# A change to a kernel

A Trainium2 kernel in Tile. Each change is traced through the code before it is run; then its result is given, and at the end why.

## The inputs

From the reference program:

~~~python
kernel_name = 'mk_adj_resnorm_d2_adj_512_b98d68'
def setup_inputs(seed: int = 0):
    np.random.seed(seed)
    _w = jnp.asarray
    def _rec_inputs():
        import jax
        import jax.numpy as jnp
        _gk = jax.random.key(seed)
        x = -0.0002928 + 1 * jax.random.normal(jax.random.fold_in(_gk, 1), (32, 512, 512), jnp.float32)
        _a = jax.random.bernoulli(jax.random.fold_in(_gk, 2), 0.0625, (512, 512))
        _a = jnp.logical_or(_a, jnp.swapaxes(_a, -1, -2))
        _a = jnp.logical_or(_a, jnp.eye(512, dtype=bool))
        _af = _a.astype(jnp.float32)
        adj = _af
        return x, adj
    x, adj = _rec_inputs()
    def _L0_gnn_setup():
        import jax, jax.numpy as jnp
        import numpy as np
        B, N, D = (4, 2048, 512)
        H, HD = (8, 64)
        key = jax.random.key(seed)
        ks = jax.random.split(key, 6)
        x = jax.random.normal(ks[0], (B, N, D), dtype=jnp.float32)
        adj = (jax.random.uniform(ks[1], (N, N)) < 0.1).astype(jnp.float32)
        adj = jnp.maximum(adj, jnp.eye(N, dtype=jnp.float32))
        s = 0.02
        Wq = jax.random.normal(ks[2], (D, H * HD), dtype=jnp.float32) * s
        Wk = jax.random.normal(ks[3], (D, H * HD), dtype=jnp.float32) * s
        Wv = jax.random.normal(ks[4], (D, H * HD), dtype=jnp.float32) * s
        bq = jnp.zeros((H * HD,), dtype=jnp.float32)
        bk = jnp.zeros((H * HD,), dtype=jnp.float32)
        bv = jnp.zeros((H * HD,), dtype=jnp.float32)
        return {'x': x, 'adj': adj, 'Wq': Wq, 'bq': bq, 'Wk': Wk, 'bk': bk, 'Wv': Wv, 'bv': bv}
    _L0_gnn_all = _L0_gnn_setup()
    _L0_gnn_in = {k: v for k, v in _L0_gnn_all.items() if k in ('Wq', 'bq', 'Wk', 'bk', 'Wv', 'bv', )}
    del _L0_gnn_all
    def _L1_gnn_setup():
        import jax, jax.numpy as jnp
        import numpy as np
        B, N, D, O = (8, 4096, 512, 512)
        key = jax.random.key(seed)
        k1, k2, k3, k4 = jax.random.split(key, 4)
        x = jax.random.normal(k1, (B, N, D), dtype=jnp.float32)
        adj = jax.random.uniform(k2, (N, N), dtype=jnp.float32)
        weight = jax.random.normal(k3, (D, O), dtype=jnp.float32) * 0.02
        bias = jax.random.normal(k4, (O,), dtype=jnp.float32) * 0.02
        return {'x': x, 'adj': adj, 'weight': weight, 'bias': bias}
    _L1_gnn_all = _L1_gnn_setup()
    _L1_gnn_in = {k: v for k, v in _L1_gnn_all.items() if k in ('weight', 'bias', )}
    del _L1_gnn_all
    return {
        "x": x,
        "adj": adj,
        "L0_gnn_Wq": _L0_gnn_in["Wq"],
        "L0_gnn_bq": _L0_gnn_in["bq"],
        "L0_gnn_Wk": _L0_gnn_in["Wk"],
        "L0_gnn_bk": _L0_gnn_in["bk"],
        "L0_gnn_Wv": _L0_gnn_in["Wv"],
        "L0_gnn_bv": _L0_gnn_in["bv"],
        "L1_gnn_weight": _L1_gnn_in["weight"],
        "L1_gnn_bias": _L1_gnn_in["bias"],
    }
~~~

## The kernel

This version passes the check below. Parts that the changes do not touch are left out, as marked.

~~~python
from contextlib import ExitStack
import concourse.bass as bass
import concourse.tile as tile
from concourse import mybir
from concourse.masks import make_identity
from concourse._compat import with_exitstack
FP = mybir.dt.float32
FR = mybir.dt.float32r
I32 = mybir.dt.int32
U8 = mybir.dt.uint8
AF = mybir.ActivationFunctionType
ALU = mybir.AluOpType
AX = mybir.AxisListType
EPS = 1e-5
NEG = -1.0e9
P = 128
HD = 64
EPSILON = 2.0 ** -12
SHRINK = 1.0 - 2.0 ** -13
SQ = 32
TURNS = 6
GROUP = 4
BOUND = 1.0e20
def load_row(nc, pool, v, name):
    t = pool.tile([P, v.shape[0]], FP, name=name)
    nc.sync.dma_start(t, bass.AP(tensor=v.tensor, offset=v.offset, ap=[[0, P], [1, v.shape[0]]]))
    return t
def load_col(nc, pool, v, name):
    t = pool.tile([P, v.shape[0] // P], FP, name=name)
    nc.sync.dma_start(t, v.rearrange("(c p) -> p c", p=P))
    return t
def load_weight(pool, w, name, queue):
    t = pool.tile([P, w.shape[0] // P, w.shape[1]], FP, name=name)
    queue.dma_start(t, w.rearrange("(c p) f -> p c f", p=P))
    return t
@with_exitstack
def general_kernel(ctx: ExitStack, tc, x, adj, Wq, bq, Wk, bk, Wv, bv, W1, b1, out):
    nc = tc.nc
    B, N, D = x.shape
    H = Wq.shape[1] // HD
    NB, DB = N // P, D // P
    root = float(HD) ** 0.5
    consts = ctx.enter_context(tc.tile_pool(name="g_consts", bufs=1))
    work = ctx.enter_context(tc.tile_pool(name="g_work", bufs=1))
    psum = ctx.enter_context(tc.tile_pool(name="g_psum", bufs=1, space=bass.MemoryType.PSUM))
    ident = consts.tile([P, P], FP, name="g_ident")
    make_identity(nc, ident)
    eps = consts.tile([P, 1], FP, name="g_eps")
# ... lines 49 to 51 left out
    wv = load_weight(consts, Wv, "g_wv", nc.scalar)
    w1 = load_weight(consts, W1, "g_w1", nc.scalar)
    bq_c = load_col(nc, consts, bq, "g_bq")
    bk_c = load_col(nc, consts, bk, "g_bk")
    bv_r = load_row(nc, consts, bv, "g_bv")
    b1_r = load_row(nc, consts, b1, "g_b1")
    adj_s = consts.tile([P, NB, N], FP, name="g_adj")
    nc.sync.dma_start(adj_s, adj.rearrange("(c p) m -> p c m", p=P))
    mask = consts.tile([P, NB, N], FP, name="g_mask")
    nc.vector.tensor_scalar(mask, adj_s, 0.0, NEG * root, op0=ALU.is_equal, op1=ALU.mult)
    def transpose(dst, src):
        for c in range(NB):
            pt = psum.tile([P, NB, P], FP, name="g_pt")
            for m in range(NB):
                nc.tensor.transpose(pt[:, m, :], src[:, c, m * P:(m + 1) * P], ident)
            nc.vector.tensor_copy(dst[:, :, c * P:(c + 1) * P], pt)
    def product(dst, left, right, bias=None, col=None):
        for r in range(NB):
            pm = psum.tile([P, N], FP, name="g_pm")
            for d in range(DB):
                nc.tensor.matmul(pm, left[:, d, r * P:(r + 1) * P], right[:, d, :],
                                 start=(d == 0), stop=(d == DB - 1))
            if bias is not None:
                nc.vector.tensor_add(dst[:, r, :], pm, bias)
            elif col is not None:
                nc.vector.tensor_scalar(dst[:, r, :], pm, col[:, r:r + 1], None, op0=ALU.add)
            else:
                nc.vector.tensor_copy(dst[:, r, :], pm)
    def norm(rows):
        stat = work.tile([P, NB, 2], FP, name="g_stat")
        for c in range(NB):
            st = work.tile([P, nc.vector.BN_STATS_DIM], FP, name="g_bnst")
            nc.vector.bn_stats(st, rows[:, c, :])
            nc.vector.bn_aggr(stat[:, c, :], st)
        rstd = work.tile([P, NB], FP, name="g_rstd")
        nc.scalar.activation(rstd, stat[:, :, 1], AF.Sqrt, bias=eps)
        nc.vector.reciprocal(rstd, rstd)
        for c in range(NB):
            nc.vector.tensor_scalar(rows[:, c, :], rows[:, c, :], stat[:, c, 0:1], rstd[:, c:c + 1],
                                    op0=ALU.subtract, op1=ALU.mult)
    adjT = consts.tile([P, NB, N], FP, name="g_adjT")
    transpose(adjT, adj_s)
    with tc.For_i(0, B, 1) as b:
        rows = work.tile([P, NB, D], FP, name="g_x")
        nc.sync.dma_start(rows, x[bass.ds(b, 1)].rearrange("o (c p) d -> p (o c) d", p=P))
        flip = work.tile([P, NB, N], FP, name="g_flip")
        transpose(flip, rows)
        q = work.tile([P, NB, N], FP, name="g_q")
        k = work.tile([P, NB, N], FP, name="g_k")
        v = work.tile([P, NB, D], FP, name="g_v")
        product(q, wq, flip, col=bq_c)
        product(k, wk, flip, col=bk_c)
        product(v, flip, wv, bias=bv_r)
        for c in range(NB):
            for h in range(H):
                lanes, hp = slice((h % 2) * HD, (h % 2 + 1) * HD), h // 2
                ps = psum.tile([P, N], FP, name="g_ps")
                nc.tensor.matmul(ps, q[lanes, hp, c * P:(c + 1) * P], k[lanes, hp, :], start=True, stop=True)
                neg = work.tile([P, N], FP, name="g_neg")
                nmax = work.tile([P, 1], FP, name="g_nmax")
                total = work.tile([P, 1], FP, name="g_sum")
                nc.vector.tensor_tensor_reduce(neg, ps, mask[:, c, :], scale=-1.0 / root, scalar=3.0e38,
                                               op0=ALU.add, op1=ALU.min, accum_out=nmax)
                e = work.tile([P, 1, N], FP, name="g_e")
                nc.scalar.activation(e[:, 0, :], neg, AF.Exp, bias=nmax, scale=-1.0, accum_out=total)
                pt = psum.tile([P, NB, P], FP, name="g_pt")
                for j in range(NB):
                    nc.tensor.transpose(pt[:, j, :], e[:, 0, j * P:(j + 1) * P], ident)
                et = work.tile([P, NB, P], FP, name="g_et")
                nc.vector.tensor_copy(et, pt)
                po = psum.tile([P, HD], FP, name="g_po")
# ... lines 123 to 126 left out
                att = work.tile([P, HD], FP, name="g_att")
                nc.vector.tensor_scalar(att, po, total, None, op0=ALU.mult)
                row = rows[:, c, h * HD:(h + 1) * HD]
                nc.vector.tensor_add(row, row, att)
        norm(rows)
        y = work.tile([P, NB, N], FP, name="g_flip")
# ... lines 133 to 135 left out
        z = work.tile([P, NB, D], FP, name="g_v")
        product(z, y, w1)
        nc.vector.tensor_add(rows, rows, z)
        norm(rows)
        nc.sync.dma_start(out[bass.ds(b, 1)].rearrange("o (c p) d -> p (o c) d", p=P), rows)
def gnn_resnorm_kernel(tc, *args):
    nc = tc.nc
    with tc.tile_pool(name="verdict", bufs=1) as keep:
        verdict = keep.tile([1, 1], I32, name="verdict")
        fast_kernel(tc, verdict, *args)
        amiss = nc.values_load(verdict[0:1, 0:1], min_val=0, max_val=1,
                               skip_runtime_bounds_check_because="it is a comparison's result, 0 or 1")
        with tc.If(amiss > 0):
            general_kernel(tc, *args)
HIGH, REST, BOTH = 0, 1, 2
@with_exitstack
def fast_kernel(ctx: ExitStack, tc, verdict, x, adj, Wq, bq, Wk, bk, Wv, bv, W1, b1, out):
    nc = tc.nc
    B, N, D = x.shape
    H = Wq.shape[1] // HD
    HP = H // 2
    NB = N // P
    DB = D // P
    assert N == 512 and D == 512 and H * HD == D and B > 3
    root = float(HD) ** 0.5
    consts = ctx.enter_context(tc.tile_pool(name="consts", bufs=1))
    work = ctx.enter_context(tc.tile_pool(name="work", bufs=2))
    psum = ctx.enter_context(tc.tile_pool(name="psum", bufs=1, space=bass.MemoryType.PSUM))
    passing = ctx.enter_context(tc.tile_pool(name="passing", bufs=2, space=bass.MemoryType.DRAM))
    ctx.enter_context(tc.manual_schedule())
    def bank(*shape):
        return psum.tile([P, *shape], FP, name="bank", tag="bank", bufs=8)
    def plain(t):
        return t.bitcast(FP)
    X, IN, TURN = {}, {}, {}
    def rows_tile(b):
        if b == B - 1:
            return work.tile([P, NB, D], FP, name="xlast", tag="wv", bufs=1)
        return work.tile([P, NB, D], FP, name="xs", bufs=2)
    def load(b):
        X[b] = rows_tile(b)
        nc.sync.dma_start(X[b], x[b].rearrange("(c p) d -> p c d", p=P))
    def load_block(b, c):
        IN[b, c] = work.tile([P, D], FP, name="xin", tag="turn", bufs=TURNS)
        (nc.scalar if c % 2 else nc.sync).dma_start(IN[b, c], x[b, c * P:(c + 1) * P, :])
    def load_squares(b, d):
        if b < B:
            IN[b, d] = work.tile([P, N // SQ, SQ], FP, name="xin", tag="turn", bufs=TURNS)
            place_squares(IN[b, d], x[b], d)
    def place_squares(t, rows, d):
        for i in range(P // SQ):
            cols = rows[:, d * P + i * SQ:d * P + (i + 1) * SQ]
            nc.sync.dma_start(t[i * SQ:(i + 1) * SQ, :, :], cols.rearrange("(j r) f -> r j f", r=SQ))
    RAW = {}
    def load_raw(which, w, m):
        if m % 2 == 0:
            RAW[which, m // 2] = work.tile([P, 2, DB, P], FP, name="e", bufs=8)
        nc.sync.dma_start(RAW[which, m // 2][:, m % 2, :, :],
                          w[:, m * P:(m + 1) * P].rearrange("(c p) f -> p c f", p=P))
    def load_halves(which, w, name, bufs):
        for i in range(2):
            RAW[which, i] = work.tile([P, 2, D], FP, name=name, bufs=bufs)
            nc.sync.dma_start(RAW[which, i], w[2 * i * P:2 * (i + 1) * P, :].rearrange("(c p) f -> p c f", p=P))
    for c in range(NB):
        load_block(0, c)
    load_raw("q", Wq, 0)
    load_raw("k", Wk, 0)
    bq_c = load_col(nc, consts, bq, "bq_c")
    bk_c = load_col(nc, consts, bk, "bk_c")
    for m in range(1, DB):
        load_raw("q", Wq, m)
        load_raw("k", Wk, m)
    last_chunk = work.tile([P, 3, DB, P], FR, name="last_chunk", tag="xs", bufs=2)
    adj_s = work.tile([P, NB, N // SQ, SQ], FP, name="xs", bufs=2)
    for c in range(NB):
        place_squares(adj_s[:, c, :, :], adj, c)
    load_halves("v", Wv, "e", 8)
    bv_r = load_row(nc, consts, bv, "bv_r")
    ident = consts.tile([P, P], FP, name="ident")
    make_identity(nc, ident)
    ones = consts.tile([P, 1], FP, name="ones")
    nc.gpsimd.memset(ones, 1.0)
    eps = consts.tile([P, 1], FP, name="eps")
    nc.gpsimd.memset(eps, EPS)
    zero = consts.tile([P, 1], FP, name="zero")
    nc.gpsimd.memset(zero, 0.0)
    watched = consts.tile([P, 2, NB, GROUP], FP, name="watched")
    nc.gpsimd.memset(watched, 0.0)
    adjT = work.tile([P, NB, N], FR, name="adjT", bufs=1)
    inexact = consts.tile([P, NB], FP, name="inexact")
    gap = consts.tile([P, NB, N], U8, name="gap")
    def adjacency(c):
        turned = TURN["adj", c] = work.tile([P, N], FP, name="turned_adj", tag="turn", bufs=TURNS)
        nc.vector.transpose(turned, adj_s[:, c, :, :].rearrange("p j f -> p (j f)"))
        nc.vector.tensor_scalar(gap[:, c, :], turned, 0.0, None, op0=ALU.is_equal)
    def keep_adjacency(c):
        nc.scalar.activation(adjT[:, c, :], TURN.pop(("adj", c)), AF.Copy)
    def load_adjacency_rows(c):
        IN["adj", c] = work.tile([P, N], FP, name="adj_rows", tag="turn", bufs=TURNS)
        nc.sync.dma_start(IN["adj", c], adj[c * P:(c + 1) * P, :])
    def look_for_low_half(c):
        rows = IN.pop(("adj", c))
        kept = work.tile([P, N], FR, name="kept", tag="turn", bufs=TURNS)
        nc.scalar.activation(kept, rows, AF.Copy)
        nc.vector.tensor_tensor(rows, rows, plain(kept), op=ALU.not_equal)
        nc.vector.tensor_reduce(inexact[:, c:c + 1], rows, axis=AX.X, op=ALU.add)
    XT, QT, KT, V = {}, {}, {}, {}
    PAIRS = GROUP // 2
    def split_high(high, a):
        nc.scalar.activation(high, a, AF.Copy, scale=EPSILON * SHRINK)
    def split_rest(rest, high, a):
        nc.vector.scalar_tensor_tensor(rest, plain(high), -1.0 / EPSILON, a, op0=ALU.mult, op1=ALU.add)
    def split_both(both, high, rest, engine=nc.gpsimd):
        engine.tensor_sub(both, plain(high), plain(rest))
    def high_of_weight(high, w):
        nc.scalar.activation(high, w, AF.Copy, scale=SHRINK / EPSILON)
    def rest_of_weight(rest, high, w):
        nc.vector.scalar_tensor_tensor(rest, w, 1.0 / EPSILON, plain(high), op0=ALU.mult, op1=ALU.subtract)
    def both_of_weight(both, high, rest):
        nc.vector.scalar_tensor_tensor(both, plain(high), -EPSILON, plain(rest), op0=ALU.mult, op1=ALU.add)
    def shrunk(w):
        temp = work.tile([P, N], FR, name="temp", tag="turn", bufs=TURNS)
        nc.scalar.activation(temp, w, AF.Copy, scale=SHRINK)
        return temp
    shared = [work.tile([P, DB, N], FR, name=f"factors{f}", bufs=1) for f in (HIGH, REST, BOTH)]
    def factors():
        return shared
    def x_transpose(c):
        if c == 0:
            XT[0] = factors()
        pt = bank(DB, P)
        for d in range(DB):
            nc.tensor.transpose(pt[:, d, :], IN[0, c][:, d * P:(d + 1) * P], ident)
        high, rest = (XT[0][f][:, :, c * P:(c + 1) * P] for f in (HIGH, REST))
        split_high(high, pt)
        split_rest(rest, high, pt)
    def x_both(c, engine):
        split_both(*(XT[0][f][:, :, c * P:(c + 1) * P] for f in (BOTH, HIGH, REST)), engine)
    def turn_squares(b, d):
        TURN[b, d] = work.tile([P, N], FP, name="turn", bufs=TURNS)
        nc.vector.transpose(TURN[b, d], IN.pop((b, d)).rearrange("p j f -> p (j f)"))
    def high_of_x(b, d):
        if d == 0:
            XT[b] = factors()
        split_high(XT[b][HIGH][:, d, :], TURN[b, d])
    def rest_of_x(b, d):
        high, rest = (XT[b][f][:, d, :] for f in (HIGH, REST))
        split_rest(rest, high, TURN.pop((b, d)))
    def both_of_x(b, d):
        split_both(*(XT[b][f][:, d, :] for f in (BOTH, HIGH, REST)))
    def turns(b):
        return [(turn_squares, b, d) for d in range(DB)] if b < B else []
    def splits_of_x(b):
        return [[(f, b, d) for d in range(DB)] if b < B else [] for f in (high_of_x, rest_of_x, both_of_x)]
    SEQUENCE = [(which, m) for m in range(DB) for which in "qk"]
    CHUNK, KEPT = {}, {}
    AHEAD = 3
    MADE = {}
    def chunk():
        return [work.tile([P, DB, P], FR, name=f"stream{f}", bufs=AHEAD) for f in (HIGH, REST, BOTH)]
    def make_chunk(n):
        which, m = SEQUENCE[n]
        if n < DB:
            made = [early[:, n, f, :, :] for f in (HIGH, REST, BOTH)]
        elif n < DB + AHEAD:
            made = chunk()
        else:
            made = [last_chunk[:, f, :, :] for f in (HIGH, REST, BOTH)]
        MADE[n] = CHUNK[0, which, m] = made
        high_of_weight(made[HIGH], RAW[which, m // 2][:, m % 2, :, :])
    def rest_of_chunk(n):
        which, m = SEQUENCE[n]
        made = MADE[n]
        rest_of_weight(made[REST], made[HIGH], RAW[which, m // 2][:, m % 2, :, :])
    def both_of_chunk(n):
        made = MADE[n]
        both_of_weight(made[BOTH], made[HIGH], made[REST])
    def finish_chunk(n):
        rest_of_chunk(n)
        both_of_chunk(n)
    def keep_chunk(n):
        which, m = SEQUENCE[n]
        kept = passing.tile([P, 3, DB, P], FP, name=f"kept_{which}{m}", bufs=1)
        KEPT[which, m] = [kept[:, f, :, :] for f in (HIGH, REST, BOTH)]
        made = MADE.pop(n)
        if DB <= n < DB + AHEAD:
            for f in (HIGH, REST, BOTH):
                nc.sync.dma_start(kept[:, f, :, :], plain(made[f]))
        else:
            nc.sync.dma_start(kept, plain(last_chunk if n >= DB else early[:, n, :, :, :]))
    def fetch_chunk(n):
        b, (which, m) = n // len(SEQUENCE), SEQUENCE[n % len(SEQUENCE)]
        if b >= B:
            return
        CHUNK[b, which, m] = chunk()
        for part, kept in zip(CHUNK[b, which, m], KEPT[which, m]):
            nc.sync.dma_start(plain(part), kept)
    def one_pass(f, pm, left, right, blocks=range(DB)):
        for d in blocks:
            nc.tensor.matmul(pm, left(f, d), right(f, d), start=(f != REST and d == 0),
                             stop=(f != HIGH and d == DB - 1))
    def three_passes(near, far, left, right):
        for f, pm in ((HIGH, near), (REST, near), (BOTH, far)):
            one_pass(f, pm, left, right)
    def finish_projection(b, which, m, near, far):
        bias, store = {"q": (bq_c, QT), "k": (bk_c, KT)}[which]
        t = store[b, m] = work.tile([P, N], FP, name=which, tag=f"{which}{m // PAIRS}", bufs=PAIRS)
        nc.scalar.activation(t, near, AF.Identity, bias=bias[:, m:m + 1], scale=1.0 + EPSILON)
        nc.vector.tensor_add(t, far, t)
    def project(b, which, m):
        n = b * len(SEQUENCE) + SEQUENCE.index((which, m))
        near, far = bank(N), bank(N)
        w, xt = CHUNK.pop((b, which, m)), XT[b]
        three_passes(near, far, lambda f, d: w[f][:, d, :], lambda f, d: xt[f][:, d, :])
        if b == 0:
            return [(finish_projection, b, which, m, near, far)]
        if (which, m) in SEQUENCE[:-AHEAD]:
            fetch_chunk(n + AHEAD)
        finish_projection(b, which, m, near, far)
    def project_first_two():
        ends = []
        xt = XT[0]
        for which, m in SEQUENCE[:2]:
            ends.append((CHUNK[0, which, m], bank(N), bank(N)))
        for f in (HIGH, REST, BOTH):
            for w, near, far in ends:
                one_pass(f, far if f == BOTH else near, lambda f, d: w[f][:, d, :], lambda f, d: xt[f][:, d, :])
        return [(finish_projection, 0, which, m, near, far) for (which, m), (w, near, far) in zip(SEQUENCE, ends)]
    def project_values(b, r):
        near, far = bank(N), bank(N)
        xt = XT[b]
        three_passes(near, far, lambda f, d: xt[f][:, d, r * P:(r + 1) * P], lambda f, d: wv[:, f, d, :])
        t = V[b, r] = work.tile([P, N], FP, name="v", bufs=NB)
        nc.vector.scalar_tensor_tensor(t, near, 1.0 + EPSILON, bv_r, op0=ALU.mult, op1=ALU.add)
        nc.vector.tensor_add(t, far, t)
    def projections(b):
        return [(project, b, which, m) for which, m in SEQUENCE] if b < B else []
    def values(b):
        return [(project_values, b, r) for r in range(NB)] if b < B else []
    STAT, RSTD, SHIFT, HIGHS, LOWS = {}, {}, {}, {}, {}
    def statistics(b, which, c):
        if b + which not in STAT:
            STAT[b + which] = work.tile([P, 2 * NB, 2], FP, name="stat", bufs=3)
            RSTD[b + which] = work.tile([P, 2 * NB], FP, name="rstd", bufs=3)
            SHIFT[b + which] = work.tile([P, 2 * NB], FP, name="shift", bufs=3)
        st = work.tile([P, nc.vector.BN_STATS_DIM], FP, name="bnst")
        nc.vector.bn_stats(st, X[b][:, c, :])
        nc.vector.bn_aggr(STAT[b + which][:, which * NB + c, :], st)
    def square_root(t, slots):
        nc.scalar.activation(RSTD[t][:, slots], STAT[t][:, slots, 1], AF.Sqrt, bias=eps)
    def invert_root(t, slots):
        rstd = RSTD[t][:, slots]
        nc.vector.reciprocal(rstd, rstd)
        for slot in range(slots.start, slots.stop):
            nc.vector.tensor_scalar(SHIFT[t][:, slot:slot + 1], STAT[t][:, slot, 0:1], RSTD[t][:, slot:slot + 1], -1.0,
                                    op0=ALU.mult, op1=ALU.mult)
    def normalise(t, slot):
        row = X[t - slot // NB][:, slot % NB, :]
        nc.scalar.activation(row, row, AF.Identity, bias=SHIFT[t][:, slot:slot + 1],
                             scale=RSTD[t][:, slot:slot + 1])
    def split(b, d):
        cols = X[b][:, :, d * P:(d + 1) * P]
        room = d // PAIRS if b == B - 2 else 0
        high = work.tile([P, NB, P], FR, name="high", tag=f"q{room}", bufs=PAIRS)
        low = work.tile([P, NB, P], FR, name="low", tag=f"k{room}", bufs=PAIRS)
        HIGHS[b, d], LOWS[b, d] = high, low
        nc.scalar.activation(high, cols, AF.Copy)
        nc.gpsimd.tensor_sub(low, cols, plain(high))
    def store(b, blocks=None):
        for c in blocks or ():
            nc.sync.dma_start(out[b, c * P:(c + 1) * P, :], X[b][:, c, :])
        if blocks is None:
            nc.sync.dma_start(out[b].rearrange("(c p) d -> p c d", p=P), X[b])
    YT = {}
    def split_y(b, d, pm, engine=nc.gpsimd):
        high, rest, both = (YT[b][f][:, d, :] for f in range(3))
        split_high(high, pm)
        split_rest(rest, high, pm)
        split_both(both, high, rest, engine)
    def aggregate(b, d):
        if d == 0:
            YT[b] = factors()
        pm = bank(N)
        parts = [part[:, m, :] for part in (HIGHS.pop((b, d)), LOWS.pop((b, d))) for m in range(NB)]
        for n, part in enumerate(parts):
            nc.tensor.matmul(pm, part, adjT[:, n % NB, :], start=(n == 0), stop=(n == 2 * NB - 1))
        if b < B - 2 and d + PAIRS < DB:
            split(b, d + PAIRS)
        split_y(b, d, pm)
    def split_rows(b, c):
        halves = work.tile([P, 2, D], FR, name="halves", tag="e", bufs=8)
        high, low = halves[:, 0, :], halves[:, 1, :]
        HIGHS[b, c], LOWS[b, c] = high, low
        row = X[b][:, c, :]
        nc.scalar.activation(high, row, AF.Copy)
        nc.gpsimd.tensor_sub(low, row, plain(high))
    def add_bias(b, c):
        nc.gpsimd.tensor_add(X[b][:, c, :], X[b][:, c, :], b1_r)
    def aggregate_rows(b, amid):
        banks = [bank(N) for _ in range(DB)]
        half = range(NB // 2), range(NB // 2, NB)
        order = [(c, d) for c in half[0] for d in range(DB)] + [(c, d) for d in range(DB) for c in half[1]]
        for c, d in order:
            for part in (HIGHS[b, c], LOWS[b, c]):
                nc.tensor.matmul(banks[d], part[:, d * P:(d + 1) * P], adjT[:, c, :],
                                 start=(c == 0 and part is HIGHS[b, c]), stop=(c == NB - 1 and part is LOWS[b, c]))
        YT[b] = factors()
        run(merge([(split_y, b, d, pm, nc.vector if d == DB - 1 else nc.gpsimd) for d, pm in enumerate(banks)], amid))
    def add_near(b, r, near):
        row = X[b][:, r, :]
        nc.vector.scalar_tensor_tensor(row, near, 1.0 + EPSILON, row, op0=ALU.mult, op1=ALU.add)
    def add_far(b, r, far):
        row = X[b][:, r, :]
        nc.vector.tensor_add(row, far, row)
    NEAR, FAR = {}, {}
    def open_banks(b):
        for table in (NEAR, FAR):
            for r in range(NB):
                table[b, r] = bank(N)
    def block(d):
        return [(r, f, range(d, d + 1)) for f in (HIGH, REST, BOTH) for r in range(NB)]
    def convolve(b, passes):
        yt = YT[b]
        for r, f, blocks in passes:
            if (b, r) not in NEAR:
                NEAR[b, r], FAR[b, r] = bank(N), bank(N)
            one_pass(f, (FAR if f == BOTH else NEAR)[b, r], lambda f, d: yt[f][:, d, r * P:(r + 1) * P],
                     lambda f, d: w1[:, f, d, :], blocks)
    def add_row(b, r):
        add_near(b, r, NEAR.pop((b, r)))
        add_far(b, r, FAR.pop((b, r)))
    def whole(r):
        return [(r, f, range(DB)) for f in (HIGH, REST, BOTH)]
    most, end = range(DB - 1), range(DB - 1, DB)
    FIRST_TWO = [(0, HIGH, most), (1, HIGH, most), (0, HIGH, end), (0, REST, range(DB)), (1, HIGH, end),
                 (0, BOTH, range(DB)), (1, REST, range(DB)), (1, BOTH, range(DB))]
    def aggregation(b):
        return [[(f, b, d) for d in range(DB)] if b >= 0 else [] for f in (split, aggregate)]
    E, ES, OUT, AT, ROWS, PART, INVERSE, TURNED, PASSED = ({} for _ in range(9))
    def scores(b, g):
        later = []
        for hp in range(g * PAIRS, (g + 1) * PAIRS):
            for j in range(NB):
                e = E[b, hp, j] = work.tile([P, 2, N], FP, name="e", bufs=8)
# ... lines 480 to 484 left out
                for s in range(2):
                    nc.vector.scalar_tensor_tensor(e[:, s, :], gap[:, j, :], NEG * root, ps[s],
                                                   op0=ALU.mult, op1=ALU.add)
                nc.scalar.activation(e, e, AF.Exp, scale=1.0 / root)
            added = [(add_exponentials, b, hp, j) for j in range(1, NB)]
            if hp % PAIRS:
                later = added
            else:
                run(added)
        return later
    def add_exponentials(b, hp, j):
        if j == 1:
            ES[b, hp] = work.tile([P, 2, N], FP, name="es", bufs=PAIRS)
        nc.gpsimd.tensor_add(ES[b, hp], ES[b, hp] if j > 1 else E[b, hp, 0], E[b, hp, j])
    def attend(b, hp):
        po = bank(N)
        for j in range(NB):
            e = E.pop((b, hp, j))
            for s in range(2):
                h = 2 * hp + s
                nc.tensor.matmul(po[s * HD:(s + 1) * HD, :], V[b, j][:, h * HD:(h + 1) * HD], e[:, s, :],
                                 start=(j == 0), stop=(j == NB - 1))
        OUT[b, hp] = po
    def turn_out(b, hp):
        po = OUT.pop((b, hp))
        at = AT[b, hp] = work.tile([P, N], FP, name="attT")
        if b == B - 1:
            nc.scalar.activation(at, po, AF.Copy)
            return
        nc.vector.transpose(at, po)
        TURNED[b, hp] = passing.tile([P, N], FP, name="turned")
        nc.sync.dma_start(TURNED[b, hp], at)
    def fetch_rows(b, hp):
        rows = ROWS[b, hp] = work.tile([P, NB, P], FP, name="rows")
        turned = TURNED.pop((b, hp)).rearrange("(i r) (c j f) -> j r c i f", r=SQ, c=NB, f=SQ)
        for j in range(P // SQ):
            nc.sync.dma_start(rows[j * SQ:(j + 1) * SQ, :, :].rearrange("p c (i f) -> p c i f", f=SQ), turned[j])
    def fold_squares(b, hp):
        if hp % PAIRS == 0:
            PART[b, hp // PAIRS] = work.tile([P, P // SQ, NB, GROUP], FP, name="part", bufs=2)
        part = PART[b, hp // PAIRS]
        es = ES.pop((b, hp))
        squares = [work.tile([P, N], FP, name="square", tag="turn", bufs=TURNS) for _ in range(2)]
        for s in range(2):
            nc.vector.transpose(squares[s], es[:, s, :])
        for s in range(2):
            nc.vector.tensor_reduce(part[:, :, :, 2 * (hp % PAIRS) + s].rearrange("p i c -> p c i"),
                                    squares[s].rearrange("p (c i f) -> p c i f", c=NB, f=SQ), axis=AX.X,
                                    op=ALU.add)
    def pass_parts(b, g):
        PASSED[b, g] = passing.tile([P, P // SQ, NB * GROUP], FP, name="passed")
        nc.sync.dma_start(PASSED[b, g], PART[b, g].rearrange("p i c h -> p i (c h)"))
    def fetch_parts(b, g):
        part = PART[b, g].rearrange("p a c h -> p a (c h)")
        passed = PASSED.pop((b, g)).rearrange("(a r) i x -> i r a x", r=SQ)
        for i in range(P // SQ):
            nc.sync.dma_start(part[i * SQ:(i + 1) * SQ, :, :], passed[i])
    def add_up(b, g):
        both = work.tile([P, 2, NB, GROUP], FP, name="inverse")
        total, inverse = both[:, 0, :, :], both[:, 1, :, :]
        nc.vector.tensor_reduce(total, PART.pop((b, g)).rearrange("p a c h -> p c h a"), axis=AX.X, op=ALU.add)
        nc.vector.reciprocal(inverse, total)
        nc.gpsimd.tensor_add(watched, watched, both)
        INVERSE[b, g] = inverse
    def inverse_of(b, hp):
        first = 2 * hp % GROUP
        return INVERSE[b, 2 * hp // GROUP][:, :, first:first + 2]
    def scale_rows(b, hp):
        rows, inverse = ROWS[b, hp], inverse_of(b, hp)
        for c in range(NB):
            for s in range(2):
                part = rows[:, c, s * HD:(s + 1) * HD]
                nc.scalar.activation(part, part, AF.Identity, bias=zero, scale=inverse[:, c, s:s + 1])
    def add_rows(b, hp):
        cols = X[b][:, :, hp * P:(hp + 1) * P]
        nc.gpsimd.tensor_add(cols, cols, ROWS.pop((b, hp)))
    def turn_back(b, hp):
        pt = OUT[b, hp] = bank(NB, 2, HD)
        for c in range(NB):
            nc.tensor.transpose(pt[:, c, :, :], AT[b, hp][:, c * P:(c + 1) * P], ident)
    def scale_last(b, hp):
        pt = OUT[b, hp]
        nc.vector.tensor_mul(pt, pt, inverse_of(b, hp)[:, :, :, None].to_broadcast([P, NB, 2, HD]))
    def add_last(b, hp):
        pt = OUT.pop((b, hp))
        cols = X[b][:, :, hp * P:(hp + 1) * P]
        nc.vector.tensor_add(cols, pt.rearrange("p c s d -> p c (s d)"), cols)
    def last_residual(b, hp):
        scale_last(b, hp)
        add_last(b, hp)
    seen = consts.tile([P, 3], FP, name="seen")
    well = consts.tile([P, 4], FP, name="well")
    def gather_guards():
        nc.vector.tensor_reduce(seen[:, 0:2], watched.rearrange("p k c h -> p k (c h)"), axis=AX.X, op=ALU.add)
        nc.vector.tensor_reduce(seen[:, 2:3], inexact, axis=AX.X, op=ALU.add)
    def judge():
        nc.vector.tensor_scalar(well[:, 0:2], seen[:, 0:2], BOUND, None, op0=ALU.is_le)
        nc.vector.tensor_scalar(well[:, 2:3], seen[:, 2:3], 0.0, None, op0=ALU.is_equal)
        nc.vector.tensor_reduce(well[:, 3:4], well[:, 0:3], axis=AX.X, op=ALU.min)
    def run(units):
        for unit in units:
            unit[0](*unit[1:])
    still = work.tile([P, N], FP, name="attT")[:, 0:P]
    nc.vector.memset(still, 0.0)
    pm = bank(P)
    def stay_warm(times):
        for _ in range(times):
            nc.tensor.matmul(pm, still, still, start=True, stop=True)
    early = work.tile([P, DB, 3, DB, P], FR, name="early", tag="w1", bufs=1)
    stay_warm(7)
    for c in range(NB):
        x_transpose(c)
        if c < 2:
            x_both(c, nc.gpsimd)
        stay_warm(1)
    for n in range(2):
        make_chunk(n)
        rest_of_chunk(n)
    stay_warm(2)
    for c in range(2, NB):
        x_both(c, nc.gpsimd if c == 2 else nc.vector)
    both_of_chunk(0)
    both_of_chunk(1)
    def load_last_weight():
        RAW["w1"] = work.tile([P, DB, D], FP, name="xs", bufs=2)
        nc.sync.dma_start(RAW["w1"], W1.rearrange("(c p) f -> p c f", p=P))
    def values_weight(d):
        return RAW["v", d // 2][:, d % 2, :]
    def split_last_weight():
        w = RAW["w1"]
        for d in range(DB):
            nc.scalar.activation(w[:, d, :], w[:, d, :], AF.Copy, scale=1.0 / EPSILON)
            nc.scalar.activation(w1[:, HIGH, d, :], w[:, d, :], AF.Copy, scale=SHRINK)
            nc.gpsimd.tensor_sub(w1[:, REST, d, :], w[:, d, :], plain(w1[:, HIGH, d, :]))
        for d in range(DB):
            nc.scalar.activation(w[:, d, :], plain(w1[:, HIGH, d, :]), AF.Copy, scale=EPSILON)
            nc.gpsimd.tensor_sub(w1[:, BOTH, d, :], plain(w1[:, REST, d, :]), w[:, d, :])
    def norm(t, which):
        if t - which < 0:
            return []
        lo, hi = which * NB, (which + 1) * NB
        return [(square_root, t, slice(lo, hi)), (invert_root, t, slice(lo, hi))] + [
            (normalise, t, slot) for slot in range(lo, hi)]
    def folds(b, g):
        return [(fold_squares, b, hp) for hp in range(g * PAIRS, (g + 1) * PAIRS)]
    def survey(b, which=1):
        return [(statistics, b, which, c) for c in range(NB)] if b >= 0 else []
    def residuals(b, g):
        return [[(f, b, hp) for hp in range(g * PAIRS, (g + 1) * PAIRS)] for f in (scale_rows, add_rows)]
    def biases(b):
        return [(add_bias, b, c) for c in range(NB)] if b >= 0 else []
    def merge(units, behind):
        merged = []
        for k in range(max(len(units), len(behind))):
            merged += units[k:k + 1] + (behind[k] if k < len(behind) else [])
        return merged
    def take_scores(b, g):
        run(scores(b, g))
    def iteration(b):
# ... lines 644 to 652 left out
        looking = 2 <= b < 2 + NB
        look = [(look_for_low_half, b - 2)] if looking else []
        sooner, later = AFTER.pop(b - 1, ([], []))
        attend(b, 0)
# ... lines 657 to 659 left out
        turn_out(b, 0)
        run(old[2:] + [(store, b - 2)] if b > 1 else sooner)
        attend(b, 1)
        turn_out(b, 1)
# ... lines 664 to 670 left out
        elif b == 1:
            roots = slice(0, NB)
            run(survey(0, 0))
            run(merge(units[:4], [waiting + [(square_root, b - 1, roots), (add_up, b, 0), (invert_root, b - 1, roots)],
                                  folded[:1], [], young[2:] + scaled]))
        else:
            run(waiting)
        attend(b, 2)
# ... lines 679 to 691 left out
        run(added + later + folded[1:])
        run(merge(units[4:], [[(pass_parts, b, 1), (fetch_parts, b, 1)] + (young[2:] if b > 1 else []), look, [(fold_squares, b + 1, 0)], splits[:2]]))
        units = values(b + 1)
        chunks = [(fetch_chunk, (b + 2) * len(SEQUENCE) + n) for n in range(AHEAD)]
        if 0 < b < B - 2:
            run(chunks)
            squares += [(fetch_rows, b, 2), (fetch_rows, b, 3), (pass_parts, b + 1, 0), (fetch_parts, b + 1, 0)]
        else:
            squares += [(fetch_rows, b, 2), (fetch_rows, b, 3), (pass_parts, b + 1, 0)] + chunks
        run(merge(units, [[(add_up, b, 1)], [(fold_squares, b + 1, 1)] + squares, later_scaled if b == B - 2 else [],
                          turned[:1] + (later_added if b == B - 2 else [])]))
        if b == B - 2:
            load(B - 1)
        if b == 0:
            split_last_weight()
        run(merge(gathered, [[unit] for unit in turned[1:]]))
        fresh, seen, shift = survey(b, 0), survey(b - 1), biases(b - 1)
        high, rest, both = divided
# ... lines 710 to 734 left out
    AFTER = {}
# ... lines 736 to 753 left out
        attend(b, 2)
        turn_out(b, 2)
        attend(b, 3)
        turn_out(b, 3)
        turn_back(b, 2)
        run(folds(b, 1)[1:] + [(pass_parts, b, 1), (fetch_parts, b, 1)] + survey(b - 2)[NB // 2:])
        elder = norm(b - 1, 1)
        run(merge(gathered, [[(turn_back, b, 3)] + elder[:1], elder[1:2], [(add_up, b, 1), (scale_last, b, 2)],
                             [(add_last, b, 2), (last_residual, b, 3)] + elder[2:] + [(store, b - 2)] + shift]))
    ends = project_first_two()
    for n in (2, 3):
        make_chunk(n)
        finish_chunk(n)
    for n in (2, 3, 4):
        make_chunk(n + 2)
        run(ends)
        finish_chunk(n + 2)
        ends = project(0, *SEQUENCE[n])
    make_chunk(7)
    adjacency(0)
    run(ends)
    finish_chunk(7)
    ends = project(0, *SEQUENCE[5])
    adjacency(1)
    run(ends)
    wv = work.tile([P, 3, DB, N], FR, name="wv", bufs=1)
    for d in range(DB):
        high_of_weight(wv[:, HIGH, d, :], values_weight(d))
    ends = project(0, *SEQUENCE[6])
    adjacency(2)
    adjacency(3)
    run(ends)
    for c in range(NB - 1):
        keep_adjacency(c)
    ends = project(0, *SEQUENCE[7])
    for d in range(DB):
        rest_of_weight(wv[:, REST, d, :], wv[:, HIGH, d, :], values_weight(d))
    run(ends)
    keep_adjacency(NB - 1)
    temps = [shrunk(values_weight(d)) for d in range(DB)]
    for d in reversed(range(DB)):
        nc.gpsimd.tensor_sub(wv[:, BOTH, d, :], plain(wv[:, REST, d, :]), plain(temps[d]))
    for n in range(AHEAD):
        keep_chunk(n)
    for d in range(2):
        load_squares(1, d)
    for n in range(AHEAD, DB + 1):
        keep_chunk(n)
    for d in range(2, DB):
        load_squares(1, d)
    for n in range(DB + 1, len(SEQUENCE)):
        keep_chunk(n)
    for n in range(AHEAD):
        fetch_chunk(len(SEQUENCE) + n)
    w1 = work.tile([P, 3, DB, N], FR, name="w1", bufs=1)
    b1_r = load_row(nc, consts, b1, "b1_r")
    take_scores(0, 0)
    load_last_weight()
    run(merge(values(0), [[unit] for unit in turns(1)]))
    high, rest, both = splits_of_x(1)
# ... lines 814 to 839 left out
    for table, name, shape in ((STAT, "stat", (2 * NB, 2)), (RSTD, "rstd", (2 * NB,)), (SHIFT, "shift", (2 * NB,))):
        table[t + 1] = work.tile([P, *shape], FP, name=name, bufs=3)
    add_near(t, 0, NEAR.pop((t, 0)))
    for r in range(NB):
# ... lines 844 to 853 left out
        if r == NB - 2:
            nc.vector.tensor_scalar(verdict, pm[0:1, 0:1], P - 0.5, None, op0=ALU.is_lt)
    sides = [X[t][:, NB - 1, side * D // 2:(side + 1) * D // 2] for side in range(2)]
    nc.vector.tensor_scalar(sides[0], sides[0], STAT[t + 1][:, slot.start, 0:1], RSTD[t + 1][:, slot],
                            op0=ALU.subtract, op1=ALU.mult)
    nc.scalar.activation(sides[1], sides[1], AF.Identity, bias=SHIFT[t + 1][:, slot], scale=RSTD[t + 1][:, slot])
    for side, engine in enumerate((nc.sync, nc.scalar)):
        engine.dma_start(out[t, (NB - 1) * P:, side * D // 2:(side + 1) * D // 2], sides[side])
_INS = ["x", "adj", "L0_gnn_Wq", "L0_gnn_bq", "L0_gnn_Wk", "L0_gnn_bk", "L0_gnn_Wv", "L0_gnn_bv",
        "L1_gnn_weight", "L1_gnn_bias"]
def kernel(**inputs):
# ... lines 865 to 869 left out
    for name in _INS:
        a = np.ascontiguousarray(inputs[name])
        arrays[f"in_{name}_dram"] = a
        args.append(nc.dram_tensor(f"in_{name}_dram", a.shape, mybir.dt.from_np(a.dtype), kind="ExternalInput").ap())
    shape = arrays["in_x_dram"].shape
    args.append(nc.dram_tensor("out_dram", shape, FP, kind="ExternalOutput").ap())
# ... lines 876 to 880 left out
~~~

## The check

Each version is built for the chip and then run in the instruction-level simulator with its race detector on. The run must end, and the outputs must be finite and agree with the reference within bounds. A version can fail by a data race, a semaphore race, a deadlock, NaN or inf, wrong values, a read of memory that it has not written, or a refusal by the build. The simulator fills memory that was never written with NaN and refuses most reads of bytes that still belong to an earlier tile. Tile gives a tile its slot at its first write; tiles of one tag take their slots in the order in which the code first writes them, while other ready work may be reordered; a deadlock over slots is found when the kernel is built.

## Change 1, to the kernel above

~~~diff
--- before.py
+++ after.py
@@ -198,18 +198,18 @@
             nc.sync.dma_start(RAW[which, i], w[2 * i * P:2 * (i + 1) * P, :].rearrange("(c p) f -> p c f", p=P))
     for c in range(NB):
         load_block(0, c)
-    load_raw("q", Wq, 0)
-    load_raw("k", Wk, 0)
-    bq_c = load_col(nc, consts, bq, "bq_c")
-    bk_c = load_col(nc, consts, bk, "bk_c")
-    for m in range(1, DB):
+    for m in range(DB):
         load_raw("q", Wq, m)
         load_raw("k", Wk, m)
+        if m == 1:
+            bq_c = load_col(nc, consts, bq, "bq_c")
+            bk_c = load_col(nc, consts, bk, "bk_c")
     last_chunk = work.tile([P, 3, DB, P], FR, name="last_chunk", tag="xs", bufs=2)
     adj_s = work.tile([P, NB, N // SQ, SQ], FP, name="xs", bufs=2)
     for c in range(NB):
         place_squares(adj_s[:, c, :, :], adj, c)
-    load_halves("v", Wv, "e", 8)
+        if c == 1:
+            load_halves("v", Wv, "e", 8)
     bv_r = load_row(nc, consts, bv, "bv_r")
     ident = consts.tile([P, P], FP, name="ident")
     make_identity(nc, ident)
@@ -247,16 +247,15 @@
         nc.vector.scalar_tensor_tensor(rest, plain(high), -1.0 / EPSILON, a, op0=ALU.mult, op1=ALU.add)
     def split_both(both, high, rest, engine=nc.gpsimd):
         engine.tensor_sub(both, plain(high), plain(rest))
-    def high_of_weight(high, w):
-        nc.scalar.activation(high, w, AF.Copy, scale=SHRINK / EPSILON)
+    def high_of_weight(high, w, engine=nc.scalar):
+        if engine is nc.vector:
+            engine.tensor_scalar(high, w, SHRINK / EPSILON, None, op0=ALU.mult)
+        else:
+            engine.activation(high, w, AF.Copy, scale=SHRINK / EPSILON)
     def rest_of_weight(rest, high, w):
         nc.vector.scalar_tensor_tensor(rest, w, 1.0 / EPSILON, plain(high), op0=ALU.mult, op1=ALU.subtract)
     def both_of_weight(both, high, rest):
         nc.vector.scalar_tensor_tensor(both, plain(high), -EPSILON, plain(rest), op0=ALU.mult, op1=ALU.add)
-    def shrunk(w):
-        temp = work.tile([P, N], FR, name="temp", tag="turn", bufs=TURNS)
-        nc.scalar.activation(temp, w, AF.Copy, scale=SHRINK)
-        return temp
     shared = [work.tile([P, DB, N], FR, name=f"factors{f}", bufs=1) for f in (HIGH, REST, BOTH)]
     def factors():
         return shared
@@ -293,7 +292,7 @@
     MADE = {}
     def chunk():
         return [work.tile([P, DB, P], FR, name=f"stream{f}", bufs=AHEAD) for f in (HIGH, REST, BOTH)]
-    def make_chunk(n):
+    def make_chunk(n, engine=nc.scalar):
         which, m = SEQUENCE[n]
         if n < DB:
             made = [early[:, n, f, :, :] for f in (HIGH, REST, BOTH)]
@@ -302,7 +301,7 @@
         else:
             made = [last_chunk[:, f, :, :] for f in (HIGH, REST, BOTH)]
         MADE[n] = CHUNK[0, which, m] = made
-        high_of_weight(made[HIGH], RAW[which, m // 2][:, m % 2, :, :])
+        high_of_weight(made[HIGH], RAW[which, m // 2][:, m % 2, :, :], engine)
     def rest_of_chunk(n):
         which, m = SEQUENCE[n]
         made = MADE[n]
@@ -352,14 +351,16 @@
         if (which, m) in SEQUENCE[:-AHEAD]:
             fetch_chunk(n + AHEAD)
         finish_projection(b, which, m, near, far)
-    def project_first_two():
+    def project_first_four():
         ends = []
         xt = XT[0]
-        for which, m in SEQUENCE[:2]:
+        for which, m in SEQUENCE[:DB]:
             ends.append((CHUNK[0, which, m], bank(N), bank(N)))
-        for f in (HIGH, REST, BOTH):
-            for w, near, far in ends:
-                one_pass(f, far if f == BOTH else near, lambda f, d: w[f][:, d, :], lambda f, d: xt[f][:, d, :])
+        for parts, some in (((HIGH,), ends), ((REST, BOTH), ends[:2]), ((REST,), ends[2:3]), ((BOTH,), ends[2:3]),
+                            ((REST,), ends[3:]), ((BOTH,), ends[3:])):
+            for f in parts:
+                for w, near, far in some:
+                    one_pass(f, far if f == BOTH else near, lambda f, d: w[f][:, d, :], lambda f, d: xt[f][:, d, :])
         return [(finish_projection, 0, which, m, near, far) for (which, m), (w, near, far) in zip(SEQUENCE, ends)]
     def project_values(b, r):
         near, far = bank(N), bank(N)
@@ -594,31 +595,33 @@
     stay_warm(7)
     for c in range(NB):
         x_transpose(c)
-        if c < 2:
-            x_both(c, nc.gpsimd)
+        x_both(c, nc.gpsimd)
         stay_warm(1)
+        if c == 1:
+            make_chunk(0, nc.vector)
+    for n in range(1, DB):
+        make_chunk(n)
+    stay_warm(2)
     for n in range(2):
-        make_chunk(n)
         rest_of_chunk(n)
-    stay_warm(2)
-    for c in range(2, NB):
-        x_both(c, nc.gpsimd if c == 2 else nc.vector)
-    both_of_chunk(0)
-    both_of_chunk(1)
+    for n in range(2):
+        both_of_chunk(n)
     def load_last_weight():
         RAW["w1"] = work.tile([P, DB, D], FP, name="xs", bufs=2)
         nc.sync.dma_start(RAW["w1"], W1.rearrange("(c p) f -> p c f", p=P))
     def values_weight(d):
         return RAW["v", d // 2][:, d % 2, :]
+    def split_in_place(parts, w, d):
+        nc.scalar.activation(w, w, AF.Copy, scale=1.0 / EPSILON)
+        nc.scalar.activation(parts[:, HIGH, d, :], w, AF.Copy, scale=SHRINK)
+        nc.gpsimd.tensor_sub(parts[:, REST, d, :], w, plain(parts[:, HIGH, d, :]))
+    def both_in_place(parts, w, d):
+        nc.scalar.activation(w, plain(parts[:, HIGH, d, :]), AF.Copy, scale=EPSILON)
+        nc.gpsimd.tensor_sub(parts[:, BOTH, d, :], plain(parts[:, REST, d, :]), w)
     def split_last_weight():
-        w = RAW["w1"]
-        for d in range(DB):
-            nc.scalar.activation(w[:, d, :], w[:, d, :], AF.Copy, scale=1.0 / EPSILON)
-            nc.scalar.activation(w1[:, HIGH, d, :], w[:, d, :], AF.Copy, scale=SHRINK)
-            nc.gpsimd.tensor_sub(w1[:, REST, d, :], w[:, d, :], plain(w1[:, HIGH, d, :]))
-        for d in range(DB):
-            nc.scalar.activation(w[:, d, :], plain(w1[:, HIGH, d, :]), AF.Copy, scale=EPSILON)
-            nc.gpsimd.tensor_sub(w1[:, BOTH, d, :], plain(w1[:, REST, d, :]), w[:, d, :])
+        for step in (split_in_place, both_in_place):
+            for d in range(DB):
+                step(w1, RAW["w1"][:, d, :], d)
     def norm(t, which):
         if t - which < 0:
             return []
@@ -760,39 +763,43 @@
         elder = norm(b - 1, 1)
         run(merge(gathered, [[(turn_back, b, 3)] + elder[:1], elder[1:2], [(add_up, b, 1), (scale_last, b, 2)],
                              [(add_last, b, 2), (last_residual, b, 3)] + elder[2:] + [(store, b - 2)] + shift]))
-    ends = project_first_two()
     for n in (2, 3):
+        finish_chunk(n)
+    ends = project_first_four()
+    for n in (4, 5):
         make_chunk(n)
-        finish_chunk(n)
-    for n in (2, 3, 4):
-        make_chunk(n + 2)
-        run(ends)
-        finish_chunk(n + 2)
-        ends = project(0, *SEQUENCE[n])
+        run(ends[:1])
+        ends = ends[1:]
+    finish_chunk(4)
+    make_chunk(6)
+    run(ends[:1])
+    finish_chunk(5)
     make_chunk(7)
+    run(ends[1:])
     adjacency(0)
+    finish_chunk(6)
+    ends = project(0, *SEQUENCE[4])
+    wv = work.tile([P, 3, DB, N], FR, name="wv", bufs=1)
     run(ends)
     finish_chunk(7)
+    for d in range(2):
+        split_in_place(wv, values_weight(d), d)
     ends = project(0, *SEQUENCE[5])
-    adjacency(1)
     run(ends)
-    wv = work.tile([P, 3, DB, N], FR, name="wv", bufs=1)
-    for d in range(DB):
-        high_of_weight(wv[:, HIGH, d, :], values_weight(d))
+    for c in range(1, 3):
+        adjacency(c)
+    for d in range(2, DB):
+        split_in_place(wv, values_weight(d), d)
     ends = project(0, *SEQUENCE[6])
-    adjacency(2)
+    run(ends)
     adjacency(3)
-    run(ends)
     for c in range(NB - 1):
         keep_adjacency(c)
     ends = project(0, *SEQUENCE[7])
-    for d in range(DB):
-        rest_of_weight(wv[:, REST, d, :], wv[:, HIGH, d, :], values_weight(d))
     run(ends)
     keep_adjacency(NB - 1)
-    temps = [shrunk(values_weight(d)) for d in range(DB)]
-    for d in reversed(range(DB)):
-        nc.gpsimd.tensor_sub(wv[:, BOTH, d, :], plain(wv[:, REST, d, :]), plain(temps[d]))
+    for d in range(DB):
+        both_in_place(wv, values_weight(d), d)
     for n in range(AHEAD):
         keep_chunk(n)
     for d in range(2):
~~~

### Trace

1. The diff, hunk by hunk.
 - Loads: the `bq_c`/`bk_c` loads move behind m=1. `load_halves("v", ...)` moves between adjacency squares 1 and 2. Tags `e`, `xs`.
 - `high_of_weight` gains an engine argument with a VectorE form, and `shrunk` goes (tag `turn`, 4 tiles fewer).
 - `make_chunk` passes the engine on.
 - `project_first_four` replaces `project_first_two`: 8 PSUM banks.
 - Warm-up part: every `x_both` is on GpSimd, `make_chunk(0, nc.vector)` comes after c=1, and chunks 1 to 3 come sooner.
 - `split_in_place`/`both_in_place` are factored out of `split_last_weight`.
 - Main sequence: chunks 4 to 7, the adjacency and `wv` are reordered. `wv` now uses the in-place helpers on the `RAW["v", ...]` tiles.

2. Loads. The loop over m covers 0..3 and m==1 occurs, so `bq_c` and `bk_c` exist before `finish_projection` reads them. Tag `e` has 8 slots: q0, k0, q1, k1 by m=2, then v0 and v1, six in all. No load waits for a slot. `values_weight(d)` reads `RAW["v", d // 2][:, d % 2, :]`; both tiles are written before any reader in the code, so the DMA dependency is recorded.

3. `make_chunk(0, nc.vector)`. Is `early` there? It is bound before `stay_warm(7)`, so yes. Output `early[:, 0, HIGH, :, :]` is [128,4,128] FR and input `RAW["q", 0][:, 0, :, :]` is [128,4,128] FP; one immediate, second operand None. VectorE already writes FR from FP in `rest_of_weight`, and both operands are in SBUF, so the form is legal. The factor is the same `SHRINK / EPSILON`. The test `engine is nc.vector` needs the attribute to give one object each time; if it did not, `activation` would be called on the vector engine and the build would stop. The Trainium skill does not say; engines stored as attributes give identity. A small risk is left.

4. Chunk order before the first projection. High: chunk 0 (VectorE), chunks 1, 2, 3 (ScalarE). Then `rest_of_chunk` 0, 1, `both_of_chunk` 0, 1, and `finish_chunk` 2, 3 before `project_first_four()`. So all three parts of chunks 0..3 are written before the matmuls that read them. `XT[0]` is whole: for each c, split_high, split_rest, then x_both on GpSimd, which reads SBUF only.

5. Banks: eight tiles of tag `bank`, bufs=8, while `pm` and four `pt` came earlier. Could `pm` block the eighth? Slots are given at first write, in the order near0..near3, far0, far1, far2, far3. `pm`'s last use is `stay_warm(2)`, ahead of the first HIGH matmul in TensorE's queue, and each `pt` is released by its splits, which wait for nothing in this projection. All eight become available. Each tile is [128,512] fp32, 2 KiB, its own bank.

6. Accumulation flags. For near0: HIGH d=0 has start, HIGH d=3 no stop, REST d=0 no start, REST d=3 stop. BOTH on far0 has start and stop. The tuple list gives HIGH for four; REST on 0, 1; BOTH on 0, 1; REST 2, BOTH 2; REST 3, BOTH 3. Every near gets HIGH then REST once and every far BOTH once. Interleaved groups sit in different banks, so no start clears another's bits. The lambdas use `w` at once, inside `one_pass`, so late binding does no harm.

7. Are all four ends run once? n=4 runs end 0 and drops it; n=5 runs end 1 and drops it; `ends[:1]` runs end 2; `ends[1:]` runs end 3. `project(0, *SEQUENCE[4])` comes after, so its two banks come from ones whose ScalarE and VectorE readers are queued already. Then 4, 5, 6, 7 each have `run(ends)` before the next.

8. Chunks 4..7: highs 4, 5, 6 take `stream` slots (bufs=3, exactly three), high 7 takes `last_chunk`. `finish_chunk(4)`, (5), (6) stand before project 4; `finish_chunk(7)` after project 4 and before project 7. Each `MADE[n]` exists when finished, and stays until `keep_chunk(n)`. `xs` has two slots: `adj_s`, written by DMA first, and `last_chunk`. `adjacency(3)` still ends `adj_s` before the W1 load wants a slot.

9. Tag `turn`, six slots: four x blocks, then adj0, adj1 in the two others, adj2, adj3 in slots of x blocks 0 and 1, already read by the transposes. Formerly four temps followed. Now squares (1,0), (1,1) take the x block 2 and 3 slots, and (1,2), (1,3) wait for `keep_adjacency(0)` and (1), earlier in ScalarE's queue and free of any wait on those DMAs. `turn_squares(1, 0)` and (1, 1) take the slots of adj2 and adj3, freed by `keep_adjacency`; (1, 2) takes that of IN(1,0), read by `turn_squares(1, 0)`. There is no cycle.

10. `wv` numerically. Old high: FR(w·SHRINK/EPSILON). New: w' = w·4096, exact, then FR(w'·SHRINK), the same. REST: w' − high, the same. Old BOTH: rest − FR(w·SHRINK); new: rest − high·EPSILON. EPSILON is a power of two, so high·EPSILON equals FR(w·SHRINK). Does `both_in_place` overwrite w before REST reads it? The ScalarE write to w follows the GpSimd read of w in code, and Tile's WAR tracking orders it across engines. Each d has its own [128,512] region and each BOTH subtraction its own w. GpSimd touches SBUF only; the partitions a core reads from an earlier Pool output (REST) are its own 16.

11. Coverage of `wv`: d=0,1 before project 5, d=2,3 after, then four `both_in_place`. That precedes `values(0)`. The v tiles in tag `e` are released by those GpSimd reads, which wait on nothing in `take_scores(0, 0)`. `split_last_weight` keeps its order: all four first steps, then four second steps, on `RAW["w1"][:, d, :]`.

12. Adjacency: c=0, then 1 and 2, then 3; `keep_adjacency` 0..2 after 3 and the last later. Each pop finds its key, and `gap` is whole before scores. No printed line still names `shrunk` or `project_first_two`; lines of `iteration`, `scores`, `last_halves` and `kernel` are left out and not judged.

13. Weighing. No ordering, slot or arithmetic fault was found. The riskiest new access is the in-place ScalarE rewrite of `RAW["v", ...]` while GpSimd reads it. It is closed by the code order of `split_in_place` before `both_in_place` with tracked dependencies. Next is the full use of eight banks, closed by `stay_warm(2)` preceding. The remainder is the identity test on the engine. The forecast is that the version passes.

Verdict before the run: it passes the check (chance of passing: 91 in 100).

### Result

The version passed the check. It also gave the right result on a Trainium2 chip.

## Why change 1 passed

A near version read memory that it had not written, or went out of bounds:

~~~text
RuntimeError: Attempt to read data for sbuf tensor early_144 (id: 36) accessed memory that's uninitialized
~~~

From that version to this one:

~~~diff
--- before.py
+++ after.py
@@ -764,7 +764,7 @@
         run(merge(gathered, [[(turn_back, b, 3)] + elder[:1], elder[1:2], [(add_up, b, 1), (scale_last, b, 2)],
                              [(add_last, b, 2), (last_residual, b, 3)] + elder[2:] + [(store, b - 2)] + shift]))
-    ends = project_first_four()
     for n in (2, 3):
         finish_chunk(n)
+    ends = project_first_four()
     for n in (4, 5):
         make_chunk(n)
~~~

The result holds because every slice of `early` that `project_first_four()` reads is written earlier in the code. `make_chunk` writes HIGH of chunks 0 to 3. `rest_of_chunk` and `both_of_chunk` write REST and BOTH of chunks 0 and 1. The loop `for n in (2, 3): finish_chunk(n)` writes those of chunks 2 and 3. The old `project_first_two` read only `SEQUENCE[:2]`, so it could stand before chunks 2 and 3 were made. The new one reads `SEQUENCE[:DB]`, four chunks, so that loop must come first.

The near version differs only in calling `project_first_four()` before the loop. Its passes `((REST,), ends[2:3])`, `((BOTH,), ends[2:3])` and the two over `ends[3:]` then read slices of `early` that only a later `finish_chunk` writes. A read placed before its write has no producer to wait for, which matches the message: `early_144` "accessed memory that's uninitialized". The message names the tensor but not the slice. The first one is likely REST of chunk 2, since its HIGH was already written.

The deciding rule comes from the code's order and the message: a read must follow the write of its bytes in the code.

The trace in hindsight. The forecast was right, and step 4 decided it: it lists all three parts of chunks 0 to 3 and places `finish_chunk` 2, 3 before `project_first_four()`. The near version's run shows that this order is needed. Step 13 ranks the in-place rewrite of `RAW["v", ...]` as the riskiest access, while the near failure lies in the order step 4 checked. Step 3's open doubt, whether `engine is nc.vector` holds, is settled as far as the build goes: the other branch would call `activation` on the vector engine, and the version built and ran. Recounts of the eight banks in step 5, the `turn` slots in step 9 and the six `e` tiles in step 2 agree with the code. Step 12 left the omitted lines unjudged.

To carry over. When a batched matmul routine is widened to consume more chunks of a tile, list every slice it now reads, part by part, and check that the call that writes each slice stands before the routine in the code.
